# A change to a kernel

A Trainium2 kernel in Tile for eight cores. Each change is traced through the code before it is run; then its result is given, and at the end why.

## The inputs

From the reference program:

~~~python
kernel_name = 'mk_sandwich_d1_jaxref_r8_72153a'
~~~

The reference program's inputs, by name, type and shape, before any split over the cores:

~~~text
L0_attn_x: bfloat16 [2, 2048, 128]
L0_attn_wq: bfloat16 [128, 1024]
L0_attn_wk_down: bfloat16 [128, 64]
L0_attn_wv_down: bfloat16 [128, 64]
L0_attn_wk_up: bfloat16 [32, 128]
L0_attn_wv_up: bfloat16 [32, 128]
L0_attn_wo: bfloat16 [1024, 128]
L0_ffn_w1_w: bfloat16 [512, 128]
L0_ffn_w1_s: bfloat16 [512]
L0_ffn_w2_w: bfloat16 [512, 128]
L0_ffn_w2_s: bfloat16 [512]
L0_ffn_h1_w: bfloat16 [512, 512]
L0_ffn_h1_s: bfloat16 [512]
L0_ffn_h2_w: bfloat16 [512, 512]
L0_ffn_h2_s: bfloat16 [512]
L0_ffn_w3_w: bfloat16 [128, 512]
L0_ffn_w3_s: bfloat16 [128]
~~~

## The kernel

This version passes the check below.

~~~python
import numpy as np
import concourse.bass as bass
import concourse.tile as tile
from concourse import mybir
from concourse.libnrt import PhysicalAddress, get_dma_mask_from_physical, logical_to_physical_core_id
ACT = mybir.ActivationFunctionType
ALU = mybir.AluOpType
F32 = mybir.dt.float32
BF16 = mybir.dt.bfloat16
EPS = 1e-5
SCALE = 128.0 ** -0.5
def _mask(src, dst):
    return 0xFFFF if src == dst else get_dma_mask_from_physical(src, dst)
def _phys(arm, r):
    return logical_to_physical_core_id(arm.logical - arm.logical % 8 + r, arm.node_id_4)
def root_of(arm):
    dst = _phys(arm, 0)
    return PhysicalAddress.from_phys(dst, node_id=arm.node_id_4), _mask(_phys(arm, arm.logical % 8), dst)
def total_inc(arm):
    return sum(_mask(_phys(arm, r), _phys(arm, 0)).bit_count() for r in range(8))
def input_shard_spec():
    return {"L0_attn_x": ("core_a", None, None)}
def kernel(tc, ins, outs):
    nc = tc.nc
    V, S, G, PE = nc.vector, nc.scalar, nc.gpsimd, nc.tensor
    out = outs[0]
    x = ins["L0_attn_x"]
    cidx = V.snap(V.partition_id() % 4, min_val=0, max_val=3)
    import contextlib
    st = contextlib.ExitStack()
    with st:
        cp = st.enter_context(tc.sbuf_pool(name="const", bufs=1))
        wk = st.enter_context(tc.sbuf_pool(name="work", bufs=2))
        pp = st.enter_context(tc.sbuf_pool(name="probs", bufs=4))
        ps_s = st.enter_context(tc.psum_pool(name="ps_s", bufs=2))
        ps_v = st.enter_context(tc.psum_pool(name="ps_v", bufs=1))
        ps_m = st.enter_context(tc.psum_pool(name="ps_m", bufs=3))
        def const(shape, dt, name):
            return cp.tile(shape, dt, name=name)
        def misc(shape, dt):
            return ps_m.tile(shape, dt, name="misc", tag="misc")
        x_sb = [const([128, 4, 128], BF16, f"x{j}") for j in range(4)]
        xv = x[0].rearrange("(j p c) d -> j p c d", j=4, p=128)
        wq_sb = const([128, 1024], BF16, "wq")
        wkd = const([128, 64], BF16, "wkd")
        wvd = const([128, 64], BF16, "wvd")
        wku = const([32, 128], BF16, "wku")
        wvu = const([32, 128], BF16, "wvu")
        wo_sb = const([128, 8, 128], BF16, "wo")
        nc.sync.dma_start(out=x_sb[0][:], in_=xv[0])
        nc.scalar.dma_start(out=wq_sb[:], in_=ins["L0_attn_wq"][:, :])
        nc.sync.dma_start(out=wku[:], in_=ins["L0_attn_wk_up"][:, :])
        nc.scalar.dma_start(out=wkd[:], in_=ins["L0_attn_wk_down"][:, :])
        nc.sync.dma_start(out=wvd[:], in_=ins["L0_attn_wv_down"][:, :])
        nc.sync.dma_start(out=x_sb[1][:], in_=xv[1])
        nc.sync.dma_start(out=x_sb[2][:], in_=xv[2])
        nc.sync.dma_start(out=x_sb[3][:], in_=xv[3])
        nc.sync.dma_start(out=wvu[:], in_=ins["L0_attn_wv_up"][:, :])
        nc.sync.dma_start(out=wo_sb[:], in_=ins["L0_attn_wo"].rearrange("(h e) d -> e h d", e=128))
        wn, sc = {}, {}
        for n in ("w1", "w2", "h1", "h2"):
            src = ins[f"L0_ffn_{n}_w"]
            w = const([128, 4, src.shape[1]], BF16, f"{n}n")
            nc.sync.dma_start(out=w[:], in_=src.rearrange("(p t) i -> p t i", t=4))
            s = const([128, 4], BF16, f"{n}s")
            nc.sync.dma_start(out=s[:], in_=ins[f"L0_ffn_{n}_s"].rearrange("(p t) -> p t", t=4))
            wn[n], sc[n] = w, s
        w3n = const([128, 512], BF16, "w3n")
        nc.sync.dma_start(out=w3n[:], in_=ins["L0_ffn_w3_w"][:, :])
        s3 = const([128, 1], BF16, "s3")
        nc.sync.dma_start(out=s3[:], in_=ins["L0_ffn_w3_s"].rearrange("(p t) -> p t", t=1))
        ident = const([128, 128], BF16, "ident")
        V.memset(ident[:], 1.0)
        G.affine_select(out=ident[:], in_=ident[:], compare_op=ALU.is_equal, fill=0.0,
                        base=0, pattern=[[-1, 128]], channel_multiplier=1)
        nhalf = const([128, 4], F32, "nhalf")
        V.memset(nhalf[:], -0.5)
        mask4 = const([128, 4, 32], BF16, "mask4")
        V.memset(mask4[:], 1.0)
        for cp_ in range(4):
            blk = mask4[32 * cp_:32 * cp_ + 32]
            G.affine_select(out=blk, in_=blk, compare_op=ALU.is_ge, fill=0.0,
                            base=-cp_, pattern=[[1, 4], [4, 32]], channel_multiplier=-4)
        mask = const([128, 32], BF16, "mask")
        V.tensor_copy(mask[:], mask4[:, bass.ds(cidx, 1), :].rearrange("p o q -> p (o q)"))
        KT = [const([128, 512], BF16, f"KT{j}") for j in range(4)]
        QT = [const([128, 4, 128], BF16, f"QT{j}") for j in range(4)]
        VL = [const([128, 4, 2, 33], BF16, f"VL{j}") for j in range(4)]
        for j in range(4):
            G.memset(VL[j][:, :, :, 32:33], 1.0)
        dg = [[const([128, 2, 4, 128], BF16, f"dg{a}{t}") for t in range(4)] for a in range(2)]
        for a in range(2):
            for t in range(1, 4):
                G.memset(dg[a][t][:, :, :, 0:32 * t], 0.0)
        wk4 = const([128, 2, 2, 32], BF16, "wk4")
        V.memset(wk4[:], 0.0)
        V.tensor_copy(wk4[:, :, 0, :], wkd[:].rearrange("p (g l) -> p g l", g=2))
        wkuT = const([128, 32], BF16, "wkuT")
        wqT = const([128, 8, 128], BF16, "wqT")
        wqk = const([128, 4, 2, 2, 32], BF16, "wqk")
        G.memset(wqk[:], 0.0)
        def prep_wqk():
            t = misc([128, 512], BF16)
            PE.transpose(t[:, 0:32], wku[:], ident[0:32, 0:32])
            S.copy(wkuT[:], t[:, 0:32])
            for hh in range(2):
                t = misc([128, 4, 128], BF16)
                for h in range(4):
                    PE.transpose(t[:, h, :], wq_sb[:, (4 * hh + h) * 128:(4 * hh + h + 1) * 128], ident[:])
                S.copy(wqT[:, 4 * hh:4 * hh + 4, :], t[:])
            t = misc([128, 2, 4, 32], F32)
            for h in range(8):
                PE.matmul(t[:, h // 4, h % 4, :], lhsT=wqT[:, h, :], rhs=wkuT[:], start=True, stop=True)
            S.copy(wqk[:, :, :, 0, :], t[:].rearrange("p g r l -> p r g l"))
        wvuT = const([128, 32], BF16, "wvuT")
        wvo = const([128, 2, 128], BF16, "wvo")
        def prep_wvo():
            t = misc([128, 512], BF16)
            PE.transpose(t[:, 0:32], wvu[:], ident[0:32, 0:32])
            V.tensor_copy(wvuT[:], t[:, 0:32])
            t = misc([128, 2, 128], F32)
            for h in range(8):
                g, r = h // 4, h % 4
                PE.matmul(t[32 * r:32 * r + 32, g, :], lhsT=wvuT[:], rhs=wo_sb[:, h, :], start=True, stop=True)
            m = wk.tile([128, 2], F32, name="wvom")
            V.tensor_reduce(m[:], t[:], axis=mybir.AxisListType.X, op=ALU.add)
            V.tensor_scalar(m[:], m[:], -1.0 / 128, None, op0=ALU.mult)
            for g in range(2):
                V.tensor_scalar(wvo[:, g, :], t[:, g, :], m[:, g:g + 1], None, op0=ALU.add)
        wT = {n: const([128, 4, 128], BF16, f"{n}T") for n in ("w1", "w2", "w3")}
        for n in ("h1", "h2"):
            wT[n] = const([128, 4, 4, 128], BF16, f"{n}T")
        def prep_ffn(n):
            if n == "w3":
                dgm = const([128, 128], BF16, "dg_w3")
                G.tensor_tensor(dgm[:], ident[:], s3[:].to_broadcast([128, 128]), op=ALU.mult)
                cen = const([128, 128], BF16, "cen_w3")
                G.memset(cen[:], -1.0 / 128)
                G.tensor_tensor(cen[:], cen[:], s3[:].to_broadcast([128, 128]), op=ALU.mult)
                t = misc([128, 4, 128], F32)
                wv = w3n[:].rearrange("d (p t) -> d t p", t=4)
                for ti in range(4):
                    PE.matmul(t[:, ti, :], lhsT=wv[:, ti, :], rhs=dgm[:], start=True, stop=False)
                    PE.matmul(t[:, ti, :], lhsT=wv[:, ti, :], rhs=cen[:], start=False, stop=True)
                V.tensor_copy(wT[n][:], t[:])
                return
            dgm = const([128, 4, 128], BF16, f"dg_{n}")
            if n == "w2":
                s = const([128, 4], BF16, "w2sh")
                G.tensor_scalar(s[:], sc[n][:], 0.5, None, op0=ALU.mult)
            else:
                s = sc[n]
            for t in range(4):
                G.tensor_tensor(dgm[:, t, :], ident[:], s[:, t:t + 1].to_broadcast([128, 128]), op=ALU.mult)
            if n in ("w1", "w2"):
                t = misc([128, 4, 128], F32)
                for to in range(4):
                    PE.matmul(t[:, to, :], lhsT=wn[n][:, to, :], rhs=dgm[:, to, :], start=True, stop=True)
                V.tensor_copy(wT[n][:], t[:])
            else:
                for ti in range(4):
                    t = misc([128, 4, 128], F32)
                    for to in range(4):
                        wv = wn[n][:, to, :].rearrange("o (p t) -> o t p", t=4)
                        PE.matmul(t[:, to, :], lhsT=wv[:, ti, :], rhs=dgm[:, to, :], start=True, stop=True)
                    V.tensor_copy(wT[n][:, ti], t[:])
        def rstd_of(var_ap, n, nm):
            r = wk.tile([128, n], F32, name=f"r_{nm}")
            e = wk.tile([128, n], F32, name=f"e_{nm}")
            V.tensor_scalar(e[:], var_ap, EPS, None, op0=ALU.add)
            G.tensor_tensor(r[:], e[:], nhalf[:, 0:n], op=ALU.pow)
            return r
        def prep_chunk(j):
            stt = wk.tile([128, 4, 6], F32, name="stt")
            mv = wk.tile([128, 4, 2], F32, name="mv")
            xn = wk.tile([128, 4, 128], BF16, name="xn")
            for c in range(4):
                V.bn_stats(stt[:, c, :], x_sb[j][:, c, :])
            for c in range(4):
                V.bn_aggr(mv[:, c, :], stt[:, c, :])
            r = rstd_of(mv[:, :, 1], 4, "ln0")
            tp = misc([128, 4, 128], BF16)
            for c in range(4):
                V.tensor_scalar(xn[:, c, :], x_sb[j][:, c, :], mv[:, c, 0:1], r[:, c:c + 1],
                                op0=ALU.subtract, op1=ALU.mult)
                PE.transpose(tp[:, c, :], xn[:, c, :], ident[:])
            xnT = wk.tile([128, 4, 4, 32], BF16, name="xnT")
            xqT = wk.tile([128, 128], BF16, name="xqT")
            V.tensor_copy(xqT[:], tp[:, bass.ds(cidx, 1), :].rearrange("p o q -> p (o q)"))
            V.tensor_copy(xnT[:], tp[:].rearrange("d c (t p) -> d t c p", t=4))
            kp = misc([128, 512], F32)
            PE.matmul(kp[:], lhsT=wk4[:].rearrange("p a b l -> p (a b l)"),
                      rhs=xnT[:].rearrange("d t c p -> d (t c p)"), start=True, stop=True)
            V.tensor_copy(KT[j][:], kp[:])
            qp = misc([128, 4, 128], F32)
            for r_ in range(4):
                PE.matmul(qp[:, r_, :], lhsT=wqk[:, r_].rearrange("p a b l -> p (a b l)"), rhs=xqT[:],
                          start=True, stop=True)
            V.tensor_copy(QT[j][:], qp[:])
            vp = misc([128, 4, 2, 32], F32)
            for t in range(4):
                PE.matmul(vp[:, t].rearrange("k g l -> k (g l)"), lhsT=xnT[:, t].rearrange("d c p -> d (c p)"),
                          rhs=wvd[:], start=True, stop=True)
            V.tensor_copy(VL[j][:, :, :, 0:32], vp[:])
        def attn(j):
            tiles = [(j, t, True) for t in range(4)] + [(k, t, False) for k in range(j) for t in range(4)]
            pv = ps_v.tile([128, 8, 33], F32, name="pv")
            sp = {}
            def emit_s(n):
                jk, t, diag = tiles[n]
                q0 = 32 * t if diag else 0
                w = 4 * (128 - q0)
                sp[n] = ps_s.tile([128, 2, 512], F32, name="sps")
                for g in range(2):
                    PE.matmul(sp[n][:, g, 0:w], lhsT=KT[jk][64 * g:64 * g + 64, t * 128:(t + 1) * 128],
                              rhs=QT[j][64 * g:64 * g + 64, :, q0:128], start=True, stop=True)
            emit_s(0)
            for n, (jk, t, diag) in enumerate(tiles):
                if n + 1 < len(tiles):
                    emit_s(n + 1)
                q0 = 32 * t if diag else 0
                w = 4 * (128 - q0)
                if diag:
                    P = dg[j % 2][t]
                else:
                    P = pp.tile([128, 2, 4, 128], BF16, name="P")
                S.activation(P[:, :, :, q0:128], sp[n][:, :, 0:w].rearrange("k g (r q) -> k g r q", r=4),
                             ACT.Exp, scale=SCALE)
                if diag:
                    pm = P[:, :, :, q0:q0 + 32].rearrange("k g r q -> k (g r) q")
                    G.tensor_tensor(pm, pm, mask[:, None, :].to_broadcast([128, 8, 32]), op=ALU.mult)
                for h in range(8):
                    g, r = h // 4, h % 4
                    PE.matmul(pv[:, h, :], lhsT=P[:, g, r, :], rhs=VL[jk][:, t, g, :],
                              start=(n == 0 and h == 0), stop=(n == len(tiles) - 1), skip_group_check=True)
            rc = wk.tile([128, 8], F32, name="rc")
            V.reciprocal(rc[:], pv[:, :, 32])
            on = wk.tile([128, 8, 32], BF16, name="on")
            V.tensor_tensor(on[:], pv[:, :, 0:32], rc[:, :, None].to_broadcast([128, 8, 32]), op=ALU.mult)
            return on
        x2s = [const([128, 128], F32, f"x2_{j}") for j in range(4)]
        xfT = [const([128, 128], BF16, f"xfT{j}") for j in range(4)]
        def post(j, on):
            tp = misc([128, 2, 128], BF16)
            for g in range(2):
                PE.transpose(tp[:, g, :], on[:, 4 * g:4 * g + 4, :].rearrange("q r l -> q (r l)"), ident[:])
            onT = wk.tile([128, 2, 128], BF16, name="onT")
            V.tensor_copy(onT[:], tp[:])
            ap_ = misc([128, 128], F32)
            for g in range(2):
                PE.matmul(ap_[:], lhsT=onT[:, g, :], rhs=wvo[:, g, :], start=(g == 0), stop=(g == 1))
            s6 = wk.tile([128, 6], F32, name="s6")
            mv = wk.tile([128, 2], F32, name="mv1")
            V.bn_stats(s6[:], ap_[:])
            V.bn_aggr(mv[:], s6[:])
            r = rstd_of(mv[:, 1:2], 1, "ln1")
            V.scalar_tensor_tensor(x2s[j][:], ap_[:], r[:, 0:1],
                                   x_sb[j][:, bass.ds(cidx, 1), :].rearrange("p o d -> p (o d)"),
                                   op0=ALU.mult, op1=ALU.add)
            s6 = wk.tile([128, 6], F32, name="s6")
            mv = wk.tile([128, 2], F32, name="mv2")
            V.bn_stats(s6[:], x2s[j][:])
            V.bn_aggr(mv[:], s6[:])
            r = rstd_of(mv[:, 1:2], 1, "ln2")
            xf = wk.tile([128, 128], BF16, name="xf")
            V.tensor_scalar(xf[:], x2s[j][:], mv[:, 0:1], r[:, 0:1], op0=ALU.subtract, op1=ALU.mult)
            tp = misc([128, 128], BF16)
            PE.transpose(tp[:], xf[:], ident[:])
            V.tensor_copy(xfT[j][:], tp[:])
        hA = [const([128, 4, 128], BF16, f"hA{j}") for j in range(4)]
        def ffn1(j):
            pa = misc([128, 4, 128], F32)
            for t in range(4):
                PE.matmul(pa[:, t, :], lhsT=wT["w1"][:, t, :], rhs=xfT[j][:], start=True, stop=True)
            pb = misc([128, 4, 128], F32)
            for t in range(4):
                PE.matmul(pb[:, t, :], lhsT=wT["w2"][:, t, :], rhs=xfT[j][:], start=True, stop=True)
            th = wk.tile([128, 4, 128], F32, name="th")
            S.activation(th[:], pa[:], ACT.Tanh, scale=0.5)
            u = wk.tile([128, 4, 128], F32, name="u")
            V.scalar_tensor_tensor(u[:], th[:], 1.0, pa[:], op0=ALU.add, op1=ALU.mult)
            V.tensor_tensor(hA[j][:], u[:], pb[:], op=ALU.mult)
        def ffn2(j, dst):
            h = hA[j]
            for n in ("h1", "h2"):
                ph = misc([128, 4, 128], F32)
                for to in range(4):
                    for ti in range(4):
                        PE.matmul(ph[:, to, :], lhsT=wT[n][:, ti, to, :], rhs=h[:, ti, :],
                                  start=(ti == 0), stop=(ti == 3))
                h = wk.tile([128, 4, 128], BF16, name=f"g{n}")
                S.activation(h[:], ph[:], ACT.Gelu)
            pf = misc([128, 128], F32)
            for ti in range(4):
                PE.matmul(pf[:], lhsT=h[:, ti, :], rhs=wT["w3"][:, ti, :], start=(ti == 0), stop=(ti == 3))
            s6 = wk.tile([128, 6], F32, name="s6")
            mv = wk.tile([128, 2], F32, name="mv3")
            V.bn_stats(s6[:], pf[:])
            V.bn_aggr(mv[:], s6[:])
            r = rstd_of(mv[:, 1:2], 1, "ln3")
            V.scalar_tensor_tensor(dst, pf[:], r[:, 0:1], x2s[j][:], op0=ALU.mult, op1=ALU.add)
        gat = const([128, 4, 8, 128], BF16, "gat")
        G.memset(gat[:], 0.0)
        res = const([128, 4, 128], BF16, "res")
        prep_wqk()
        prep_chunk(0)
        on = attn(0)
        prep_wvo()
        post(0, on)
        prep_chunk(1)
        on = attn(1)
        post(1, on)
        for n in ("w1", "w2", "h1", "h2", "w3"):
            prep_ffn(n)
        prep_chunk(2)
        on = attn(2)
        post(2, on)
        prep_chunk(3)
        for j in range(3):
            ffn1(j)
        on = attn(3)
        post(3, on)
        ffn1(3)
        with tc.collective(replica_groups=[list(range(8))], shared_outs=[gat[:]], sems=4) as cc:
            for j in range(4):
                ffn2(j, res[:, j, :])
            for j in range(4):
                for arm in tc.SwitchCoreId([mybir.EngineType.Pool]):
                    rank = arm.logical % 8
                    root, emask = root_of(arm)
                    cc.remote_dma(gat[:, j, rank, :], res[:, j, :], remote_sem=cc.sems[j],
                                  pid=root.pnc, routing_id=root.rid, dma_engine_mask=emask)
                    if rank == 0:
                        cc.wait_inc(cc.sems[j], total_inc(arm), acquire=[gat[:, j]])
            for j in range(4):
                nc.sync.dma_start(
                    out=out.rearrange("b (j i c) d -> j i b (c d)", j=4, i=128)[j],
                    in_=gat[:, j].rearrange("i (b c) d -> i b (c d)", b=2))
~~~

## The check

Each version is built for the chip and then run in the instruction-level simulator with its race detector on. The run must end, and the outputs must be finite and agree with the reference within bounds. A version can fail by a data race, a semaphore race, a deadlock, NaN or inf, wrong values, a read of memory that it has not written, or a refusal by the build. The simulator fills memory that was never written with NaN and refuses most reads of bytes that still belong to an earlier tile. Tile gives a tile its slot at its first write; tiles of one tag take their slots in the order in which the code first writes them, while other ready work may be reordered; a deadlock over slots is found when the kernel is built.

## Change 1, to the kernel above

~~~diff
--- before.py
+++ after.py
@@ -48,11 +48,11 @@
         wvu = const([32, 128], BF16, "wvu")
         wo_sb = const([128, 8, 128], BF16, "wo")
         nc.sync.dma_start(out=x_sb[0][:], in_=xv[0])
+        nc.scalar.dma_start(out=wku[:], in_=ins["L0_attn_wk_up"][:, :])
         nc.scalar.dma_start(out=wq_sb[:], in_=ins["L0_attn_wq"][:, :])
-        nc.sync.dma_start(out=wku[:], in_=ins["L0_attn_wk_up"][:, :])
-        nc.scalar.dma_start(out=wkd[:], in_=ins["L0_attn_wk_down"][:, :])
-        nc.sync.dma_start(out=wvd[:], in_=ins["L0_attn_wv_down"][:, :])
+        nc.sync.dma_start(out=wkd[:], in_=ins["L0_attn_wk_down"][:, :])
         nc.sync.dma_start(out=x_sb[1][:], in_=xv[1])
+        nc.scalar.dma_start(out=wvd[:], in_=ins["L0_attn_wv_down"][:, :])
         nc.sync.dma_start(out=x_sb[2][:], in_=xv[2])
         nc.sync.dma_start(out=x_sb[3][:], in_=xv[3])
         nc.sync.dma_start(out=wvu[:], in_=ins["L0_attn_wv_up"][:, :])
@@ -75,31 +75,42 @@
                         base=0, pattern=[[-1, 128]], channel_multiplier=1)
         nhalf = const([128, 4], F32, "nhalf")
         V.memset(nhalf[:], -0.5)
-        mask4 = const([128, 4, 32], BF16, "mask4")
-        V.memset(mask4[:], 1.0)
-        for cp_ in range(4):
-            blk = mask4[32 * cp_:32 * cp_ + 32]
-            G.affine_select(out=blk, in_=blk, compare_op=ALU.is_ge, fill=0.0,
-                            base=-cp_, pattern=[[1, 4], [4, 32]], channel_multiplier=-4)
-        mask = const([128, 32], BF16, "mask")
-        V.tensor_copy(mask[:], mask4[:, bass.ds(cidx, 1), :].rearrange("p o q -> p (o q)"))
+        epst = const([128, 1], F32, "epst")
+        V.memset(epst[:], EPS)
+        wk4 = const([128, 2, 2, 32], BF16, "wk4")
+        V.memset(wk4[:], 0.0)
+        wqk = const([128, 4, 2, 2, 32], BF16, "wqk")
+        V.memset(wqk[:], 0.0)
+        warm = const([128, 2], F32, "warm")
+        S.activation(warm[:, 0:1], epst[:], ACT.Sqrt)
         KT = [const([128, 512], BF16, f"KT{j}") for j in range(4)]
         QT = [const([128, 4, 128], BF16, f"QT{j}") for j in range(4)]
         VL = [const([128, 4, 2, 33], BF16, f"VL{j}") for j in range(4)]
         for j in range(4):
-            G.memset(VL[j][:, :, :, 32:33], 1.0)
+            V.memset(VL[j][:, :, :, 32:33], 1.0)
         dg = [[const([128, 2, 4, 128], BF16, f"dg{a}{t}") for t in range(4)] for a in range(2)]
-        for a in range(2):
+        for t in range(1, 4):
+            V.memset(dg[0][t][:, :, :, 0:32 * t], 0.0)
+        mask4 = const([128, 4, 32], BF16, "mask4")
+        V.memset(mask4[:], 1.0)
+        mask = const([128, 32], BF16, "mask")
+        gat = const([128, 4, 8, 128], BF16, "gat")
+        res = const([128, 4, 128], BF16, "res")
+        def late_consts():
+            for cp_ in range(4):
+                blk = mask4[32 * cp_:32 * cp_ + 32]
+                G.affine_select(out=blk, in_=blk, compare_op=ALU.is_ge, fill=0.0,
+                                base=-cp_, pattern=[[1, 4], [4, 32]], channel_multiplier=-4)
+            V.tensor_copy(mask[:], mask4[:, bass.ds(cidx, 1), :].rearrange("p o q -> p (o q)"))
+        def late_memsets():
             for t in range(1, 4):
-                G.memset(dg[a][t][:, :, :, 0:32 * t], 0.0)
-        wk4 = const([128, 2, 2, 32], BF16, "wk4")
-        V.memset(wk4[:], 0.0)
-        V.tensor_copy(wk4[:, :, 0, :], wkd[:].rearrange("p (g l) -> p g l", g=2))
+                G.memset(dg[1][t][:, :, :, 0:32 * t], 0.0)
+        def gat_memset(j):
+            G.memset(gat[:, j], 0.0)
         wkuT = const([128, 32], BF16, "wkuT")
         wqT = const([128, 8, 128], BF16, "wqT")
-        wqk = const([128, 4, 2, 2, 32], BF16, "wqk")
-        G.memset(wqk[:], 0.0)
         def prep_wqk():
+            V.tensor_copy(wk4[:, :, 0, :], wkd[:].rearrange("p (g l) -> p g l", g=2))
             t = misc([128, 512], BF16)
             PE.transpose(t[:, 0:32], wku[:], ident[0:32, 0:32])
             S.copy(wkuT[:], t[:, 0:32])
@@ -118,6 +129,7 @@
             t = misc([128, 512], BF16)
             PE.transpose(t[:, 0:32], wvu[:], ident[0:32, 0:32])
             V.tensor_copy(wvuT[:], t[:, 0:32])
+            yield
             t = misc([128, 2, 128], F32)
             for h in range(8):
                 g, r = h // 4, h % 4
@@ -127,6 +139,7 @@
             V.tensor_scalar(m[:], m[:], -1.0 / 128, None, op0=ALU.mult)
             for g in range(2):
                 V.tensor_scalar(wvo[:, g, :], t[:, g, :], m[:, g:g + 1], None, op0=ALU.add)
+            yield
         wT = {n: const([128, 4, 128], BF16, f"{n}T") for n in ("w1", "w2", "w3")}
         for n in ("h1", "h2"):
             wT[n] = const([128, 4, 4, 128], BF16, f"{n}T")
@@ -137,12 +150,14 @@
                 cen = const([128, 128], BF16, "cen_w3")
                 G.memset(cen[:], -1.0 / 128)
                 G.tensor_tensor(cen[:], cen[:], s3[:].to_broadcast([128, 128]), op=ALU.mult)
+                yield
                 t = misc([128, 4, 128], F32)
                 wv = w3n[:].rearrange("d (p t) -> d t p", t=4)
                 for ti in range(4):
                     PE.matmul(t[:, ti, :], lhsT=wv[:, ti, :], rhs=dgm[:], start=True, stop=False)
                     PE.matmul(t[:, ti, :], lhsT=wv[:, ti, :], rhs=cen[:], start=False, stop=True)
                 V.tensor_copy(wT[n][:], t[:])
+                yield
                 return
             dgm = const([128, 4, 128], BF16, f"dg_{n}")
             if n == "w2":
@@ -152,11 +167,13 @@
                 s = sc[n]
             for t in range(4):
                 G.tensor_tensor(dgm[:, t, :], ident[:], s[:, t:t + 1].to_broadcast([128, 128]), op=ALU.mult)
+            yield
             if n in ("w1", "w2"):
                 t = misc([128, 4, 128], F32)
                 for to in range(4):
                     PE.matmul(t[:, to, :], lhsT=wn[n][:, to, :], rhs=dgm[:, to, :], start=True, stop=True)
                 V.tensor_copy(wT[n][:], t[:])
+                yield
             else:
                 for ti in range(4):
                     t = misc([128, 4, 128], F32)
@@ -164,6 +181,7 @@
                         wv = wn[n][:, to, :].rearrange("o (p t) -> o t p", t=4)
                         PE.matmul(t[:, to, :], lhsT=wv[:, ti, :], rhs=dgm[:, to, :], start=True, stop=True)
                     V.tensor_copy(wT[n][:, ti], t[:])
+                    yield
         def rstd_of(var_ap, n, nm):
             r = wk.tile([128, n], F32, name=f"r_{nm}")
             e = wk.tile([128, n], F32, name=f"e_{nm}")
@@ -171,6 +189,7 @@
             G.tensor_tensor(r[:], e[:], nhalf[:, 0:n], op=ALU.pow)
             return r
         def prep_chunk(j):
+            head = j == 0
             stt = wk.tile([128, 4, 6], F32, name="stt")
             mv = wk.tile([128, 4, 2], F32, name="mv")
             xn = wk.tile([128, 4, 128], BF16, name="xn")
@@ -178,7 +197,14 @@
                 V.bn_stats(stt[:, c, :], x_sb[j][:, c, :])
             for c in range(4):
                 V.bn_aggr(mv[:, c, :], stt[:, c, :])
-            r = rstd_of(mv[:, :, 1], 4, "ln0")
+            if head:
+                r = wk.tile([128, 4], F32, name="r_ln0")
+                S.activation(r[:], mv[:, :, 1], ACT.Sqrt, bias=epst[:, 0:1])
+                S.activation(warm[:, 1:2], epst[:], ACT.Exp)
+                V.reciprocal(r[:], r[:])
+            else:
+                r = rstd_of(mv[:, :, 1], 4, "ln0")
+            yield
             tp = misc([128, 4, 128], BF16)
             for c in range(4):
                 V.tensor_scalar(xn[:, c, :], x_sb[j][:, c, :], mv[:, c, 0:1], r[:, c:c + 1],
@@ -187,65 +213,41 @@
             xnT = wk.tile([128, 4, 4, 32], BF16, name="xnT")
             xqT = wk.tile([128, 128], BF16, name="xqT")
             V.tensor_copy(xqT[:], tp[:, bass.ds(cidx, 1), :].rearrange("p o q -> p (o q)"))
-            V.tensor_copy(xnT[:], tp[:].rearrange("d c (t p) -> d t c p", t=4))
-            kp = misc([128, 512], F32)
-            PE.matmul(kp[:], lhsT=wk4[:].rearrange("p a b l -> p (a b l)"),
-                      rhs=xnT[:].rearrange("d t c p -> d (t c p)"), start=True, stop=True)
-            V.tensor_copy(KT[j][:], kp[:])
+            if head:
+                S.copy(xnT[:], tp[:].rearrange("d c (t p) -> d t c p", t=4))
+            else:
+                V.tensor_copy(xnT[:], tp[:].rearrange("d c (t p) -> d t c p", t=4))
+            yield
             qp = misc([128, 4, 128], F32)
             for r_ in range(4):
                 PE.matmul(qp[:, r_, :], lhsT=wqk[:, r_].rearrange("p a b l -> p (a b l)"), rhs=xqT[:],
                           start=True, stop=True)
             V.tensor_copy(QT[j][:], qp[:])
+            yield
+            kp = misc([128, 512], F32)
+            PE.matmul(kp[:], lhsT=wk4[:].rearrange("p a b l -> p (a b l)"),
+                      rhs=xnT[:].rearrange("d t c p -> d (t c p)"), start=True, stop=True)
+            if head:
+                S.copy(KT[j][:], kp[:])
+            else:
+                V.tensor_copy(KT[j][:], kp[:])
+            yield
             vp = misc([128, 4, 2, 32], F32)
             for t in range(4):
                 PE.matmul(vp[:, t].rearrange("k g l -> k (g l)"), lhsT=xnT[:, t].rearrange("d c p -> d (c p)"),
                           rhs=wvd[:], start=True, stop=True)
             V.tensor_copy(VL[j][:, :, :, 0:32], vp[:])
-        def attn(j):
-            tiles = [(j, t, True) for t in range(4)] + [(k, t, False) for k in range(j) for t in range(4)]
-            pv = ps_v.tile([128, 8, 33], F32, name="pv")
-            sp = {}
-            def emit_s(n):
-                jk, t, diag = tiles[n]
-                q0 = 32 * t if diag else 0
-                w = 4 * (128 - q0)
-                sp[n] = ps_s.tile([128, 2, 512], F32, name="sps")
-                for g in range(2):
-                    PE.matmul(sp[n][:, g, 0:w], lhsT=KT[jk][64 * g:64 * g + 64, t * 128:(t + 1) * 128],
-                              rhs=QT[j][64 * g:64 * g + 64, :, q0:128], start=True, stop=True)
-            emit_s(0)
-            for n, (jk, t, diag) in enumerate(tiles):
-                if n + 1 < len(tiles):
-                    emit_s(n + 1)
-                q0 = 32 * t if diag else 0
-                w = 4 * (128 - q0)
-                if diag:
-                    P = dg[j % 2][t]
-                else:
-                    P = pp.tile([128, 2, 4, 128], BF16, name="P")
-                S.activation(P[:, :, :, q0:128], sp[n][:, :, 0:w].rearrange("k g (r q) -> k g r q", r=4),
-                             ACT.Exp, scale=SCALE)
-                if diag:
-                    pm = P[:, :, :, q0:q0 + 32].rearrange("k g r q -> k (g r) q")
-                    G.tensor_tensor(pm, pm, mask[:, None, :].to_broadcast([128, 8, 32]), op=ALU.mult)
-                for h in range(8):
-                    g, r = h // 4, h % 4
-                    PE.matmul(pv[:, h, :], lhsT=P[:, g, r, :], rhs=VL[jk][:, t, g, :],
-                              start=(n == 0 and h == 0), stop=(n == len(tiles) - 1), skip_group_check=True)
-            rc = wk.tile([128, 8], F32, name="rc")
-            V.reciprocal(rc[:], pv[:, :, 32])
-            on = wk.tile([128, 8, 32], BF16, name="on")
-            V.tensor_tensor(on[:], pv[:, :, 0:32], rc[:, :, None].to_broadcast([128, 8, 32]), op=ALU.mult)
-            return on
+            yield
         x2s = [const([128, 128], F32, f"x2_{j}") for j in range(4)]
         xfT = [const([128, 128], BF16, f"xfT{j}") for j in range(4)]
-        def post(j, on):
+        def post(j):
+            on = ons[j]
             tp = misc([128, 2, 128], BF16)
             for g in range(2):
                 PE.transpose(tp[:, g, :], on[:, 4 * g:4 * g + 4, :].rearrange("q r l -> q (r l)"), ident[:])
             onT = wk.tile([128, 2, 128], BF16, name="onT")
             V.tensor_copy(onT[:], tp[:])
+            yield
             ap_ = misc([128, 128], F32)
             for g in range(2):
                 PE.matmul(ap_[:], lhsT=onT[:, g, :], rhs=wvo[:, g, :], start=(g == 0), stop=(g == 1))
@@ -257,16 +259,19 @@
             V.scalar_tensor_tensor(x2s[j][:], ap_[:], r[:, 0:1],
                                    x_sb[j][:, bass.ds(cidx, 1), :].rearrange("p o d -> p (o d)"),
                                    op0=ALU.mult, op1=ALU.add)
+            yield
             s6 = wk.tile([128, 6], F32, name="s6")
             mv = wk.tile([128, 2], F32, name="mv2")
             V.bn_stats(s6[:], x2s[j][:])
             V.bn_aggr(mv[:], s6[:])
             r = rstd_of(mv[:, 1:2], 1, "ln2")
+            yield
             xf = wk.tile([128, 128], BF16, name="xf")
             V.tensor_scalar(xf[:], x2s[j][:], mv[:, 0:1], r[:, 0:1], op0=ALU.subtract, op1=ALU.mult)
             tp = misc([128, 128], BF16)
             PE.transpose(tp[:], xf[:], ident[:])
             V.tensor_copy(xfT[j][:], tp[:])
+            yield
         hA = [const([128, 4, 128], BF16, f"hA{j}") for j in range(4)]
         def ffn1(j):
             pa = misc([128, 4, 128], F32)
@@ -280,6 +285,7 @@
             u = wk.tile([128, 4, 128], F32, name="u")
             V.scalar_tensor_tensor(u[:], th[:], 1.0, pa[:], op0=ALU.add, op1=ALU.mult)
             V.tensor_tensor(hA[j][:], u[:], pb[:], op=ALU.mult)
+            yield
         def ffn2(j, dst):
             h = hA[j]
             for n in ("h1", "h2"):
@@ -299,28 +305,102 @@
             V.bn_aggr(mv[:], s6[:])
             r = rstd_of(mv[:, 1:2], 1, "ln3")
             V.scalar_tensor_tensor(dst, pf[:], r[:, 0:1], x2s[j][:], op0=ALU.mult, op1=ALU.add)
-        gat = const([128, 4, 8, 128], BF16, "gat")
-        G.memset(gat[:], 0.0)
-        res = const([128, 4, 128], BF16, "res")
+        steps = []
+        for j in range(4):
+            dt = [(j, j, t, True) for t in range(4)]
+            ot = [(j, k, t, False) for k in range(j) for t in range(4)]
+            seq = ot + dt if j == 1 else dt + ot
+            steps += [(*e, i == 0, i == len(seq) - 1) for i, e in enumerate(seq)]
+        N = len(steps)
+        sps, Ps, pvs, ons = {}, {}, {}, {}
+        def emit_s(n):
+            j, jk, t, diag, first, last = steps[n]
+            q0 = 32 * t if diag else 0
+            w = 4 * (128 - q0)
+            sps[n] = ps_s.tile([128, 2, 512], F32, name="sps")
+            for g in range(2):
+                PE.matmul(sps[n][:, g, 0:w], lhsT=KT[jk][64 * g:64 * g + 64, t * 128:(t + 1) * 128],
+                          rhs=QT[j][64 * g:64 * g + 64, :, q0:128], start=True, stop=True)
+        def emit_exp(n):
+            j, jk, t, diag, first, last = steps[n]
+            q0 = 32 * t if diag else 0
+            w = 4 * (128 - q0)
+            P = dg[j % 2][t] if diag else pp.tile([128, 2, 4, 128], BF16, name="P")
+            Ps[n] = P
+            S.activation(P[:, :, :, q0:128], sps[n][:, :, 0:w].rearrange("k g (r q) -> k g r q", r=4),
+                         ACT.Exp, scale=SCALE)
+            if diag:
+                pm = P[:, :, :, q0:q0 + 32].rearrange("k g r q -> k (g r) q")
+                G.tensor_tensor(pm, pm, mask[:, None, :].to_broadcast([128, 8, 32]), op=ALU.mult)
+        def emit_pv(n):
+            j, jk, t, diag, first, last = steps[n]
+            if first:
+                pvs[j] = ps_v.tile([128, 8, 33], F32, name="pv")
+            pv = pvs[j]
+            for h in range(8):
+                g, r = h // 4, h % 4
+                PE.matmul(pv[:, h, :], lhsT=Ps[n][:, g, r, :], rhs=VL[jk][:, t, g, :],
+                          start=(first and h == 0), stop=last, skip_group_check=True)
+            if last:
+                rc = wk.tile([128, 8], F32, name="rc")
+                V.reciprocal(rc[:], pv[:, :, 32])
+                on = const([128, 8, 32], BF16, f"on{j}")
+                V.tensor_tensor(on[:], pv[:, :, 0:32], rc[:, :, None].to_broadcast([128, 8, 32]), op=ALU.mult)
+                ons[j] = on
+        def run(g):
+            for _ in g:
+                pass
+        def chain(*gs):
+            for g in gs:
+                yield from g
+        def call(f, *a):
+            f(*a)
+            yield
+        order = tc.manual_schedule(engines={mybir.EngineType.PE, mybir.EngineType.Activation})
+        order.__enter__()
+        c0 = prep_chunk(0)
+        next(c0)
         prep_wqk()
-        prep_chunk(0)
-        on = attn(0)
-        prep_wvo()
-        post(0, on)
-        prep_chunk(1)
-        on = attn(1)
-        post(1, on)
-        for n in ("w1", "w2", "h1", "h2", "w3"):
-            prep_ffn(n)
-        prep_chunk(2)
-        on = attn(2)
-        post(2, on)
-        prep_chunk(3)
-        for j in range(3):
-            ffn1(j)
-        on = attn(3)
-        post(3, on)
-        ffn1(3)
+        run(c0)
+        late_consts()
+        c1 = prep_chunk(1)
+        next(c1)
+        emit_s(0)
+        emit_s(1)
+        late_memsets()
+        fill = {
+            0: [c1],
+            4: [chain(prep_chunk(2)), chain(prep_wvo())],
+            12: [chain(prep_chunk(3), *[prep_ffn(n) for n in ("w1", "w2")]), chain(*[call(gat_memset, j) for j in range(4)])],
+            14: ["l0"],
+            16: ["l1"],
+            24: [chain(*[prep_ffn(n) for n in ("h1", "h2", "w3")])],
+            27: ["l2"],
+        }
+        active = []
+        late = {
+            "l0": lambda: chain(post(0), ffn1(0)),
+            "l1": lambda: chain(post(1), ffn1(1)),
+            "l2": lambda: chain(post(2), ffn1(2)),
+        }
+        for n in range(N):
+            emit_exp(n)
+            if n + 2 < N:
+                emit_s(n + 2)
+            if n > 0:
+                emit_pv(n - 1)
+            active += [late[g]() if g in late else g for g in fill.get(n, [])]
+            if n < 4:
+                next(c1, None)
+            for g in list(active):
+                if next(g, "end") == "end":
+                    active.remove(g)
+        emit_pv(N - 1)
+        for g in active:
+            run(g)
+        order.__exit__(None, None, None)
+        run(post(3))
+        run(ffn1(3))
         with tc.collective(replica_groups=[list(range(8))], shared_outs=[gat[:]], sems=4) as cc:
             for j in range(4):
                 ffn2(j, res[:, j, :])
~~~

### Trace

1. The diff, in order.
   - DMA hunk: `wku` and `wvd` move to the scalar queue, `wkd` to sync.
   - Constants hunk: new `epst` and `warm`; `wk4`, `wqk`, `mask4`, `gat`, `res` move up; memsets split into `late_consts`, `late_memsets` and `gat_memset(j)`; the `wk4` copy moves into `prep_wqk`.
   - Generator hunks: `yield` is added to `prep_wvo`, `prep_ffn`, `prep_chunk`, `post` and `ffn1`.
   - `prep_chunk`: chunk 0 uses Sqrt plus reciprocal, and some copies move to ScalarE; Q goes ahead of K.
   - `attn` is replaced by `steps`, `emit_s`, `emit_exp` and `emit_pv`; `on` becomes a const per j.
   - Driver: `fill`, `late` and `active` interleave the generators inside `manual_schedule` for PE and Activation.

2. DMA hunk. Is each weight still loaded before a reader? All loads are traced before `prep_wqk` and `prep_chunk(0)`, under the same names, so Tile sees each read after its write. Closed.

3. Constants. `epst` is written by `V.memset(epst[:], EPS)` before the warm activation reads it. `wk4` gets its memset, then its copy at the top of `prep_wqk`. `mask4` gets its memset before `late_consts` selects on it, and `mask` is copied inside `late_consts`, which runs before `emit_exp(0)`. `dg[0][t]` is cleared early; `dg[1][t]` is cleared by `late_memsets` before the loop, and j=1 first uses it at a later step. The two Pool instructions on `mask4` and the VectorE ops are ordered by Tile's tracking.

4. Chunk 0. `S.activation(r[:], mv[:, :, 1], ACT.Sqrt, bias=epst[:, 0:1])` gives sqrt(var+eps); the VectorE reciprocal gives rstd. This is the route the Trainium skill's ScalarE page prescribes in place of `Rsqrt`, though it orders the reciprocal first. The value is the same mathematically.

5. PSUM. `sps` is [128,2,512] fp32, 2 banks, times 2 slots is 4; `pv` is 8·33·4 = 1056 bytes, 1 bank; `misc` is 3 banks. The total is 8, as before. `emit_s(n + 2)` follows `emit_exp(n)`, which reads the slot being reused. The first `emit_pv` of each j allocates `pv` after the previous j's `last` branch traced its readers. Only h=0 of the first step starts the bank, as the PSUM page allows for groups sharing a bank with disjoint columns. Closed.

6. Step numbers. j=0 takes n=0..3, j=1 takes 4..11 (off-diagonal first), j=2 takes 12..23, j=3 takes 24..39; N is 40.

7. Chunk 1 against its readers. `c1` is advanced once before the loop, then twice at n=0 (xnT/xqT, QT) and twice at n=1 (KT, VL). `emit_s(4)` is issued at n=2 and reads `QT[1]` and `KT[0]`; both exist. At n=2 the first `next(c1, None)` exhausts it and the second returns "end", so it is removed. `emit_s(8)` at n=6 reads `KT[1]`. Closed.

8. Chunk 2 starts at n=4: stats at 4, xnT at 5, QT at 6, KT at 7, VL at 8. `emit_s(12)` is issued at n=10 and `emit_pv(12)` at n=13. `prep_wvo` finishes at n=5, ahead of `post(0)`. Closed.

9. Chunk 3 starts at n=12: stats 12, xnT 13, QT 14, KT 15, VL 16. `emit_s(24)` is issued at n=22. Closed. The same chain then continues into `prep_ffn("w1")` and `prep_ffn("w2")`, each having two yields on this path: one after the `dgm` products, one after `V.tensor_copy(wT[n][:], t[:])`. So w1 takes n=17 (dgm) and n=18 (wT written); w2 takes n=19 (dgm) and n=20 (wT written).

10. Does `ffn1(0)` come after n=20? `fill[14]` is "l0", that is `chain(post(0), ffn1(0))`, appended and advanced from n=14 on. `post` has four yields: after `onT` (n=14), after `x2s` (n=15), after the ln2 `r` (n=16), after `xfT` (n=17). At n=18 the chain enters `ffn1(0)`, whose body runs whole before its single yield.

11. At n=18 `active` holds the chunk-3 chain ahead of l0 (the gat chain has ended). The chunk-3 chain is advanced first and writes `wT["w1"]`, so the `pa` matmuls read written weights. Then `ffn1(0)` traces `PE.matmul(pb[:, t, :], lhsT=wT["w2"][:, t, :], ...)`. The only writer of `wT["w2"]` is the n=20 copy, two iterations later.

12. Could something advance the w2 chain faster? The extra `next` is only under `if n < 4` and only for `c1`. `chain` uses `yield from`, so each generator yields exactly its own yields, and moving to the next generator costs no extra step. Nothing else writes `wT["w2"]`: it is a const tile with no memset. Could dependency tracking wait for it? Dependencies follow traced order, so the n=18 read has no earlier writer; the later copy is merely ordered after that read. PE order is also held manual, so the w2 producing matmuls (n=20) stand behind the read in the PE stream.

13. The remaining late work. "l1" starts at 16: `ffn1(1)` at n=20, after w2 is copied in the same iteration because its chain is first in `active`; valid. "l2" at 27 needs `ons[2]`, written by `emit_pv(23)` at n=24. The h1, h2 and w3 chain starts at 24 and has 5+5+2=12 yields, ending at n=35, ahead of `ffn2`. `gat` memsets finish by n=15. The collective is unchanged.

14. Weighing. The attention reordering, slot use and masks all hold. One read is out of order on every schedule: the `pb` matmuls of `ffn1(0)` take `wT["w2"]` before any write, when the tile has not yet had its first write and so has no slot of its own. The forecast is a read of never-written memory. NaN downstream would be only its consequence.

Verdict before the run: it reads memory that it has not written, or goes out of bounds (chance of passing: 4 in 100).

### Result

The version read memory that it had not written, or went out of bounds.

~~~text
concourse.bass_interp.WorkerFailure: Worker process crashed during simulation: 1 (exit code 1), 2 (exit code 1), 3 (exit code 1), 4 (exit code 1), 5 (exit code 1), 6 (exit code 1), 7 (exit code 1), 8 (exit code 1)
Worker 1 raised RuntimeError: Attempt to read data for sbuf tensor w2T_204 (id: 61) accessed memory that's uninitialized
(The other workers' errors are in this exception's `raised`, and on stderr.)
~~~

## Trying a fix

Steps 9 to 12 already found this: `w2T_204` is `wT["w2"]`, which `ffn1(0)` reads at n=18, ahead of its only writer at n=20. A repair must trace that read later; moving the `fill` key of "l0" suffices and keeps chunk 3 first.

~~~diff
--- before.py
+++ after.py
@@ -373,6 +373,6 @@
             4: [chain(prep_chunk(2)), chain(prep_wvo())],
             12: [chain(prep_chunk(3), *[prep_ffn(n) for n in ("w1", "w2")]), chain(*[call(gat_memset, j) for j in range(4)])],
-            14: ["l0"],
-            16: ["l1"],
+            16: ["l0"],
+            18: ["l1"],
             24: [chain(*[prep_ffn(n) for n in ("h1", "h2", "w3")])],
             27: ["l2"],
~~~

`post(0)` now takes n=16 to 19 and `ffn1(0)` n=20, where the older chain in `active` writes `wT["w2"]` first. `ffn1(1)` moves to n=22, still before "l2" at 27, so the two-step spacing and the overlap in the `wk` slots stay. No space is added. The crash may have hidden a later fault, in the collective or in the bounds, but the other reads follow their writes. Chance of passing: 88 in 100.

The patched version passed the check.

The run confirms the order of `fill` and that nothing behind the crash fails the check; the patched version was not run on a chip. The patch cures the fault. It gives up the interleaving of `post(0)` with trips 14 and 15, and "l1" starts two trips later too. The sentence before the patch, "A repair must trace that read later", is false: tracing the write of `wT["w2"]` earlier, ahead of trip 18's `ffn1(0)`, would also supply the order.

## Why change 1 failed

The rule comes from the check: bytes must be written before they are read. Tile orders a read after the writes traced before it, so a read traced ahead of its only writer has nothing to wait for. The first kernel was protected by running `prep_ffn` for all five weights before any `ffn1`.

A chip would be harmed too (not run): the PE order is manual and places the `pb` matmuls ahead of those that produce w2, so they would multiply whatever bytes lie there.

The trace in hindsight. The forecast before the first run was right, and steps 9 to 12 decided it. Step 3 is false in a side remark, "The two Pool instructions on `mask4`": `for cp_ in range(4)` issues four, and the closure is unaffected. Step 1 is false where it lists `mask4` among the constants that move up, since its tile and memset move down, below `dg`; `late_consts` also holds selects and a copy, no memset. Nothing later rested on either. No second fault was named, and none showed. The patched version supports the closures on attention order, PSUM slots and masks, in the simulator only. No step rested on left-out lines.

To carry over. When straight-line calls become generators advanced one yield per loop trip, count the trip at which each weight's only writer is traced and the trip at which its first reader is. Being started earlier in the list does not ensure that the writer comes first.
